# Transformer layer: soft-capped causal grouped-query attention, then a mixture-of-experts block

A Trainium2 kernel in raw Bass, and a series of changes to it. Each change is traced through the code, then its result is given.

`attention` gives each engine its own program, and the four compute engines run the same numbered steps: five steps per query head, ten opening steps, a loop over three rounds of `g` with 20 steps each, and a closing round. In a step PE issues the scores two steps ahead and weighs the values, ScalarE applies Tanh and Exp, VectorE splits probabilities into high and low parts (ScalarE writes the high part in steps 1 and 3 of a head) and sums them, and GpSimd applies the causal mask and computes inverse roots. The query norm (`sum_squares`, `mean_square`, `spread_rms`, `normalise_q`) and the softmax sums (`sum_keys`, the reciprocal, the spread of `inv_sum`, the `o_norm` product) share the PSUM banks `x_ps[b]`, one per half of the queries; the norms of heads -3, -1 and 1 use `o_ps` instead. Order between engines comes only from semaphores: `Signal.value(g, n)` is the count reached once event `n` of round `g` is done. `experts` then runs the expert layers on `resT` in the same style.

## The inputs

The reference program's inputs, by name, type and shape:

~~~text
L0_attn_x: float32 [1, 1024, 256]
L0_attn_wq: float32 [2048, 256]
L0_attn_wk: float32 [512, 256]
L0_attn_wv: float32 [512, 256]
L0_attn_wo: float32 [256, 2048]
L0_attn_q_gamma: float32 [128]
L0_attn_k_gamma: float32 [128]
L0_ffn_sw1: float32 [2, 256, 176]
L0_ffn_sb1: float32 [2, 176]
L0_ffn_sw2: float32 [2, 176, 256]
L0_ffn_sb2: float32 [2, 256]
L0_ffn_rw1: float32 [32, 256, 176]
L0_ffn_rb1: float32 [32, 176]
L0_ffn_rw2: float32 [32, 176, 256]
L0_ffn_rb2: float32 [32, 256]
L0_ffn_router_w: float32 [256, 32]
L0_ffn_router_b: float32 [32]
~~~

## The kernel

This version passes the check below. Parts that the changes do not touch are left out, as marked.

~~~python
from contextlib import ExitStack
import concourse.bass as bass
from concourse import mybir
F32 = mybir.dt.float32
F32R = mybir.dt.float32r
U32 = mybir.dt.uint32
ALU = mybir.AluOpType
ACT = mybir.ActivationFunctionType
AX = mybir.AxisListType
P = 128
T, D = 1024, 256
H, KVH, HD = 16, 4, 128
G = H // KVH
NT = T // P
DC = D // P
QB = 512
NB = T // QB
CAP, RMS_EPS, LN_EPS = 50.0, 1e-6, 1e-5
SCALE = HD ** -0.5
NE, NS, HID, TOPK = 32, 2, 176, 6
EROWS = P // NE
NROUTED = HID // EROWS
NSHARED = -(-NS * HID // P)
HEAD_STEPS = (
# ... lines 25 to 30 left out
STEP_WIDTH = (1024, 1024, 512, 1024, 1024)
STEP_MASKS = (((0, 1, 128), (512, 2, 128)), (), ((0, 2, 256),), (), ((0, 1, 128), (512, 2, 128)))
STEP_ADDS = (
# ... lines 34 to 39 left out
NSTEP = len(HEAD_STEPS)
STEPS = G * NSTEP
PAIRS = NB * G
HI_ON_ACT = (1, 3)
HALF = NT // NB
LOOP_START = 10
def last_step(p):
    return NSTEP * (p // NB) + (2, 4)[p % NB]
def pairs(n, lag, end):
    return [p for p in range(NB * end // NSTEP) if last_step(p) + lag == n]
def q_heads(n, lead, end):
    return [j for j in range(2, end // NSTEP) if NSTEP * j - lead == n]
def q_halves(n, leads, end):
    return [(j, b) for b in range(NB) for j in q_heads(n, leads[b], end)]
OUT_UNITS = [(b, d) for b in range(NB) for d in range(DC)]
OUT_STEP = 25
LOOP, LAST = 2 * STEPS, STEPS
def slots(uses):
    return {u: (i % 2, uses[i - 2] if i >= 2 else None) for i, u in enumerate(uses)}
def step_uses(n, end):
    uses = []
    if OUT_STEP <= n < OUT_STEP + len(OUT_UNITS):
        uses.append(("out", n - OUT_STEP))
    if n + 2 < end:
        uses.append(("scores", n + 2))
    uses += [("q", j) for j in q_heads(n, 10, end)]
    return uses
FIRST_USES = [u for k in range(KVH) for u in (("q", k - KVH), ("v", k))] + [("q", 0), ("q", 1), ("scores", 0), ("scores", 1)]
PLAN_FIRST = slots(FIRST_USES + [u for n in range(LOOP_START) for u in step_uses(n, LOOP)])
CARRIED = [("scores", LOOP_START), ("scores", LOOP_START + 1)]
PLAN_LOOP = slots(CARRIED + [u for n in range(LOOP_START, LOOP_START + STEPS) for u in step_uses(n, LOOP)])
PLAN_LAST = slots(CARRIED + [u for n in range(LOOP_START, LOOP_START + STEPS) for u in step_uses(n, LAST)])
# ... lines 72 to 74 left out
    def __init__(self, sem, per_round=1, credit=0, unit=1):
        self.sem, self.per_round, self.credit, self.unit = sem, per_round, credit, unit
    def value(self, g, n):
        return g * (self.per_round * self.unit) + (n + 1 + self.credit) * self.unit
def f32(ap):
    return ap.bitcast(F32)
def split3(stat_hi, stat_lo, move_hi, move_lo):
    return ((stat_hi, move_hi), (stat_lo, move_hi), (stat_hi, move_lo))
ADDS = [(h, i, a) for h in range(LOOP // NSTEP) for i in range(NSTEP) for a in STEP_ADDS[i]]
def last_add(n):
    return max(k for k, (h, i, _) in enumerate(ADDS) if NSTEP * h + i == n)
def attention(nc, kept, dram):
    resT, ident, minus_half = kept["resT"], kept["ident"], kept["minus_half"]
    with ExitStack() as ctx:
        def sb(name, shape, dt=F32):
            return ctx.enter_context(nc.sbuf_tensor(name, shape, dt))
        def signal(name, per_round=1, credit=0, unit=1):
            return Signal(ctx.enter_context(nc.semaphore(name)), per_round, credit, unit)
# ... lines 93 to 107 left out
        v_all = sb("v_all", [P, KVH, NT, HD])
        kT_hi, kT_lo = sb("kT_hi", [P, T], F32R), sb("kT_lo", [P, T], F32R)
        v_hi, v_lo = sb("v_hi", [P, NT, HD], F32R), sb("v_lo", [P, NT, HD], F32R)
        capped = sb("capped", [P, 2, 1024])
        prob = sb("prob", [P, 2, 1024])
        prob_hi, prob_lo = sb("prob_hi", [P, 2, 1024], F32R), sb("prob_lo", [P, 2, 1024], F32R)
        prob_sum = sb("prob_sum", [P, 2, NB, QB])
        inv_sum = sb("inv_sum", [P, NB, HALF])
        o_raw = sb("o_raw", [P, NB, QB])
        o_norm = sb("o_norm", [P, NB, QB])
        oT_hi, oT_lo = sb("oT_hi", [P, G, T], F32R), sb("oT_lo", [P, G, T], F32R)
        wkv_raw = [capped[:, n, :].rearrange("p (c k) -> p c k", c=DC) for n in range(2)]
        wkv_hi = [oT_hi[:, n, :].rearrange("p (c k) -> p c k", c=DC) for n in range(2)]
        wkv_lo = [oT_lo[:, n, :].rearrange("p (c k) -> p c k", c=DC) for n in range(2)]
        psum = ctx.enter_context(nc.psum_tensor("psum_attn", [P, 8, 512], F32))
# ... lines 123 to 125 left out
        def norm_ps(j, b):
            return (o_ps if j in (1, -1, -3) else x_ps)[b]
        def square_of(j):
            return prob[:, 0, :] if j in (1, -1, -3) else q_square[:]
        def raw_of(j):
            return prob[:, 1, :] if j in (1, -1, -3) else q_raw[:]
# ... lines 132 to 173 left out
        def hi_event(n):
            h, i = divmod(n, NSTEP)
            if i in HI_ON_ACT:
                return hi_act, h * len(HI_ON_ACT) + HI_ON_ACT.index(i)
            rest = [j for j in range(NSTEP) if j not in HI_ON_ACT]
            return hi_dve, h * len(rest) + rest.index(i)
        def mask_event(n):
            return 3 * (n // NSTEP) + (n % NSTEP) // 2
        def q_dst(j, b):
            return k_norm[:, j + KVH, b * QB:(b + 1) * QB] if j < 0 else q_norm[:, b, :]
        block = ctx.enter_context(nc.Block())
        @block.sync
        def _(sp):
            sp.dma_start(resT[:], dram["xT"]).then_inc(x_in.sem, 16)
            for n in range(2):
                sp.dma_start(wkv_raw[n], dram["wkv"][n]).then_inc(wkv_in[n].sem, 16)
# ... lines 190 to 199 left out
        def _(pool):
            nc.gpsimd.memset(ones[:], 1.0).then_inc(consts.sem, 1)
            nc.gpsimd.memset(minus_half[:], -0.5).then_inc(consts.sem, 1)
            nc.gpsimd.memset(ident[:], 0.0).then_inc(consts.sem, 1)
            nc.gpsimd.memset(causal[:], 1.0).then_inc(consts.sem, 1)
            pool.wait_ge(consts.sem, consts.value(0, 3))
            nc.gpsimd.affine_select(out=ident[:], in_=ident[:], compare_op=ALU.not_equal, fill=1.0, base=0,
                                    pattern=[[-1, P]], channel_multiplier=1).then_inc(consts.sem, 1)
            nc.gpsimd.affine_select(out=causal[:], in_=causal[:], compare_op=ALU.is_ge, fill=0.0, base=0,
                                    pattern=[[0, 2], [1, P]], channel_multiplier=-1).then_inc(consts.sem, 1)
            pool.wait_ge(consts.sem, consts.value(0, 5))
            def inverse_rms(g, j, b):
                pool.wait_ge(q_var_done.sem, q_var_done.value(g, NB * j + b))
                nc.gpsimd.tensor_tensor(q_rinv[:, b, :], q_var[:, b, :], minus_half[:, 0:HALF],
                                        ALU.pow).then_inc(q_rinv_done.sem, 1)
            def step(g, n, end):
                if n < end and STEP_MASKS[n % NSTEP]:
                    pool.wait_ge(exp_done.sem, exp_done.value(g, n))
                    for first, blocks, stride in STEP_MASKS[n % NSTEP]:
                        part = prob[:, n % 2, first:first + blocks * stride].rearrange(
                            "p (b c) -> p b c", b=blocks)[:, :, 0:P]
                        last = nc.gpsimd.tensor_tensor(part, part, causal[:, 0:blocks, :], ALU.mult)
                    last.then_inc(masked.sem, 1)
                for j, b in q_halves(n, (7, 5), end):
                    inverse_rms(g, j, b)
            for j in range(-KVH, 2):
                for b in range(NB):
                    inverse_rms(0, j, b)
            for n in range(LOOP_START):
                step(0, n, LOOP)
            with pool.Fori(0, KVH - 1) as g:
                for n in range(LOOP_START, LOOP_START + STEPS):
                    step(g, n, LOOP)
            for n in range(LOOP_START, LOOP_START + STEPS):
                step(KVH - 1, n, LAST)
        @block.scalar
        def _(act):
            act.wait_ge(x_in.sem, x_in.value(0, 0))
            nc.scalar.activation(xT_hi[:], resT[:], ACT.Copy).then_inc(x_hi_done.sem, 1)
            act.wait_ge(wkv_in[1].sem, wkv_in[1].value(0, 0))
            nc.scalar.activation(wkv_hi[1], wkv_raw[1], ACT.Copy).then_inc(wkv_hi_done[1].sem, 1)
            act.wait_ge(gammas_in.sem, gammas_in.value(0, 0))
            def wq_hi_half(g, r):
                act.wait_ge(wq_in.sem, wq_in.value(g, r))
                if r > 0:
                    act.wait_ge(q_projected.sem, q_projected.value(g, G * r - 1))
                nc.scalar.activation(wq_hi[:], wq_raw[:], ACT.Copy).then_inc(wq_hi_done.sem, 1)
            def k_hi(g, r, b):
                cols = slice(b * QB, (b + 1) * QB)
                src = k_norm[:, r, cols] if isinstance(g, int) and g == 0 and r == 0 else k_norm[:, bass.ds(g + r, 1), cols]
                nc.scalar.activation(kT_hi[:, cols], src, ACT.Copy).then_inc(k_hi_done.sem, 1)
            def v_hi_half(g, r, b):
                tiles = slice(b * HALF, (b + 1) * HALF)
                src = v_all[:, r, tiles, :] if isinstance(g, int) and g == 0 and r == 0 else v_all[:, bass.ds(g + r, 1), tiles, :]
                nc.scalar.activation(v_hi[:, tiles, :], src, ACT.Copy).then_inc(v_hi_done.sem, 1)
            def leave_slot(g, j, plan):
                s, _ = plan["q", j]
                act.wait_ge(q_projected.sem, q_projected.value(g, j))
                before = j - 2 if j < 2 else j - 1
                if before >= -KVH:
                    act.wait_ge(q_summed.sem, q_summed.value(g, NB * before + NB - 1))
                nc.scalar.activation(square_of(j), slot[s], ACT.Square).then_inc(q_squared.sem, 1)
                if before >= -KVH:
                    act.wait_ge(q_normed.sem, q_normed.value(g, NB * before + NB - 1))
                gamma = gammas[:, 1:2] if j < 0 else gammas[:, 0:1]
                nc.scalar.activation(raw_of(j), slot[s], ACT.Copy, scale=gamma).then_inc(q_copied.sem, 1)
            def q_hi(g, j, b):
                act.wait_ge(q_normed.sem, q_normed.value(g, NB * j + b))
                nc.scalar.activation(qT_hi[:, j % 2, b * QB:(b + 1) * QB], q_norm[:, b, :],
                                     ACT.Copy).then_inc(q_hi_done.sem, 1)
            def step(g, n, end, plan):
                if n == LOOP_START and end == LOOP:
                    wq_hi_half(g, 1)
                for j in q_heads(n, 7, end):
                    leave_slot(g, j, plan)
                if n < end:
                    s, w = n % 2, STEP_WIDTH[n % NSTEP]
                    act.wait_ge(scored.sem, scored.value(g, n))
                    nc.scalar.activation(capped[:, s, 0:w], slot[plan["scores", n][0]][:, 0:w], ACT.Tanh,
                                         scale=SCALE / CAP).then_inc(tanh_done.sem, 1)
                    act.wait_ge(tanh_done.sem, tanh_done.value(g, n))
                    if n >= 2:
                        act.wait_ge(added.sem, added.value(g, last_add(n - 2)))
                    nc.scalar.activation(prob[:, s, 0:w], capped[:, s, 0:w], ACT.Exp,
                                         scale=CAP).then_inc(exp_done.sem, 1)
                    if n % NSTEP in HI_ON_ACT:
                        act.wait_ge(exp_done.sem, exp_done.value(g, n))
                        if n >= 2:
                            act.wait_ge(weighted.sem, weighted.value(g, n - 2))
                        nc.scalar.activation(prob_hi[:, s, 0:w], prob[:, s, 0:w], ACT.Copy).then_inc(hi_act.sem, 1)
                if n in (STEPS - 2, STEPS - 1) and end == LOOP:
                    k_hi(g, 1, n - (STEPS - 2))
                if n in (STEPS, STEPS + 1) and end == LOOP:
                    act.wait_ge(weighted.sem, weighted.value(g, n - 2))
                    v_hi_half(g, 1, n - STEPS)
                for p in pairs(n, 2, end):
                    act.wait_ge(weighted.sem, weighted.value(g, last_step(p)))
                    if p >= NB:
                        act.wait_ge(o_normed.sem, o_normed.value(g, p - NB))
                    nc.scalar.activation(o_raw[:, p % NB, :], o_ps[p % NB], ACT.Copy).then_inc(o_copied.sem, 1)
                for j, b in q_halves(n, (4, 2), end):
                    q_hi(g, j, b)
                for p in pairs(n, 6, end):
                    h, b = divmod(p, NB)
                    act.wait_ge(o_normed.sem, o_normed.value(g, p))
                    if p >= PAIRS:
                        act.wait_ge(out_projected.sem, out_projected.value(g, DC * b + DC - 1))
                    nc.scalar.activation(oT_hi[:, h % G, b * QB:(b + 1) * QB], o_norm[:, b, :],
                                         ACT.Copy).then_inc(o_hi_done.sem, 1)
                if n == LOOP_START + 2:
                    act.wait_ge(wo_in.sem, wo_in.value(g, 0))
                    nc.scalar.activation(wo_hi[:], wo_raw[:], ACT.Copy).then_inc(wo_hi_done.sem, 1)
# ... lines 312 to 339 left out
        def _(dve):
            dve.sem_inc(wo_split.sem, 1)
            def lo(out, whole, hi):
                return nc.vector.tensor_tensor(out, whole, f32(hi), ALU.subtract)
            dve.wait_ge(wkv_in[0].sem, wkv_in[0].value(0, 0))
            nc.vector.tensor_copy(wkv_hi[0], wkv_raw[0]).then_inc(wkv_hi_done[0].sem, 1)
            dve.wait_ge(wkv_hi_done[0].sem, wkv_hi_done[0].value(0, 0))
            lo(wkv_lo[0], wkv_raw[0], wkv_hi[0]).then_inc(wkv_split[0].sem, 1)
            dve.wait_ge(x_hi_done.sem, x_hi_done.value(0, 0))
            lo(xT_lo[:], resT[:], xT_hi[:]).then_inc(x_lo_done.sem, 1)
            dve.wait_ge(wkv_hi_done[1].sem, wkv_hi_done[1].value(0, 0))
            lo(wkv_lo[1], wkv_raw[1], wkv_hi[1]).then_inc(wkv_split[1].sem, 1)
            def wq_lo_half(g, r):
                dve.wait_ge(wq_hi_done.sem, wq_hi_done.value(g, r))
                lo(wq_lo[:], wq_raw[:], wq_hi[:]).then_inc(wq_split.sem, 1)
            def k_lo(g, r, b):
                cols = slice(b * QB, (b + 1) * QB)
                src = k_norm[:, r, cols] if isinstance(g, int) and g == 0 and r == 0 else k_norm[:, bass.ds(g + r, 1), cols]
                dve.wait_ge(k_hi_done.sem, k_hi_done.value(g, NB * r + b))
                lo(kT_lo[:, cols], src, kT_hi[:, cols]).then_inc(k_split.sem, 1)
            def v_lo_half(g, r, b):
                tiles = slice(b * HALF, (b + 1) * HALF)
                src = v_all[:, r, tiles, :] if isinstance(g, int) and g == 0 and r == 0 else v_all[:, bass.ds(g + r, 1), tiles, :]
                dve.wait_ge(v_hi_done.sem, v_hi_done.value(g, NB * r + b))
                lo(v_lo[:, tiles, :], src, v_hi[:, tiles, :]).then_inc(v_split.sem, 1)
            def mean_square(g, j, b):
                dve.wait_ge(q_summed.sem, q_summed.value(g, NB * j + b))
                if j > -KVH:
                    dve.wait_ge(q_rinv_done.sem, q_rinv_done.value(g, NB * (j - 1) + b))
                nc.vector.tensor_scalar(q_var[:, b, :], norm_ps(j, b)[:, 0:HALF], 1.0 / HD, RMS_EPS, ALU.mult,
                                        ALU.add).then_inc(q_var_done.sem, 1)
            def normalise_q(g, j, b):
                dve.wait_ge(q_spread.sem, q_spread.value(g, NB * j + b))
                dve.wait_ge(q_copied.sem, q_copied.value(g, j))
                nc.vector.tensor_tensor(q_dst(j, b), raw_of(j)[:, b * QB:(b + 1) * QB], norm_ps(j, b),
                                        ALU.mult).then_inc(q_normed.sem, 1)
            def q_lo(g, j, b):
                dve.wait_ge(q_hi_done.sem, q_hi_done.value(g, NB * j + b))
                cols = slice(b * QB, (b + 1) * QB)
                lo(qT_lo[:, j % 2, cols], q_norm[:, b, :], qT_hi[:, j % 2, cols]).then_inc(q_split.sem, 1)
            def step(g, n, end, plan):
                if n == LOOP_START and end == LOOP:
                    wq_lo_half(g, 1)
                for p in pairs(n, 5, end):
                    b = p % NB
                    dve.wait_ge(spread.sem, spread.value(g, p))
                    dve.wait_ge(o_copied.sem, o_copied.value(g, p))
                    if p >= NB:
                        dve.wait_ge(o_hi_done.sem, o_hi_done.value(g, p - NB))
                    nc.vector.tensor_tensor(o_norm[:, b, :], o_raw[:, b, :], x_ps[b], ALU.mult).then_inc(o_normed.sem, 1)
                h, i = divmod(n, NSTEP)
                s, w = n % 2, STEP_WIDTH[i]
                if n < end:
                    if STEP_MASKS[i]:
                        dve.wait_ge(masked.sem, masked.value(g, mask_event(n)))
                    if n >= 2:
                        dve.wait_ge(weighted.sem, weighted.value(g, n - 2))
                    if i not in HI_ON_ACT:
                        nc.vector.tensor_copy(prob_hi[:, s, 0:w], prob[:, s, 0:w]).then_inc(hi_dve.sem, 1)
                    hi_done, event = hi_event(n)
                    dve.wait_ge(hi_done.sem, hi_done.value(g, event))
                    lo(prob_lo[:, s, 0:w], prob[:, s, 0:w], prob_hi[:, s, 0:w]).then_inc(prob_split.sem, 1)
                if n in (STEPS - 2, STEPS - 1) and end == LOOP:
                    k_lo(g, 1, n - (STEPS - 2))
                if OUT_STEP < n <= OUT_STEP + len(OUT_UNITS):
                    u = n - OUT_STEP - 1
                    b, d = OUT_UNITS[u]
                    cols = slice(b * QB, (b + 1) * QB)
                    dve.wait_ge(out_projected.sem, out_projected.value(g, u))
                    nc.vector.tensor_tensor(resT[:, d, cols], resT[:, d, cols], slot[plan["out", u][0]][:, 0:QB],
                                            ALU.add).then_inc(res_added.sem, 1)
                for j, b in q_halves(n, (6, 4), end):
                    normalise_q(g, j, b)
                for j, b in q_halves(n, (7, 5), end):
                    mean_square(g, j, b)
                if n < end:
                    for k, (head, at, (b, (c0, c1), first, second)) in enumerate(ADDS):
                        if NSTEP * head + at != n:
                            continue
                        to = prob_sum[:, h % 2, b, c0:c1]
                        one = prob[:, s, first:first + c1 - c0]
                        if second is None:
                            dve.wait_ge(added.sem, added.value(g, k - 1))
                            add = nc.vector.tensor_tensor(to, to, one, ALU.add)
                        else:
                            if h >= 2:
                                dve.wait_ge(sums_done.sem, sums_done.value(g, NB * (h - 2) + b))
                            if second == "copy":
                                add = nc.vector.tensor_copy(to, one)
                            else:
                                add = nc.vector.tensor_tensor(to, one, prob[:, s, second:second + c1 - c0], ALU.add)
                        add.then_inc(added.sem, 1)
                for p in pairs(n, 3, end):
                    dve.wait_ge(sums_done.sem, sums_done.value(g, p))
                    nc.vector.reciprocal(inv_sum[:, p % NB, :], x_ps[p % NB][:, 0:HALF]).then_inc(inv_done.sem, 1)
                for j, b in q_halves(n, (3, 2), end):
                    q_lo(g, j, b)
                for p in pairs(n, 7, end):
                    h, b = divmod(p, NB)
                    cols = slice(b * QB, (b + 1) * QB)
                    dve.wait_ge(o_hi_done.sem, o_hi_done.value(g, p))
                    lo(oT_lo[:, h % G, cols], o_norm[:, b, :], oT_hi[:, h % G, cols]).then_inc(o_split.sem, 1)
                if n in (STEPS, STEPS + 1) and end == LOOP:
                    v_lo_half(g, 1, n - STEPS)
                if n == LOOP_START + 3:
                    dve.wait_ge(wo_hi_done.sem, wo_hi_done.value(g, 0))
                    lo(wo_lo[:], wo_raw[:], wo_hi[:]).then_inc(wo_split.sem, 1)
            for j in range(-KVH, 2):
                for b in range(NB):
                    mean_square(0, j, b)
                if j == -KVH:
                    wq_lo_half(0, 0)
                for b in range(NB):
                    normalise_q(0, j, b)
                    if j >= 0:
                        q_lo(0, j, b)
                if j == -1:
                    for b in range(NB):
                        k_lo(0, 0, b)
                        v_lo_half(0, 0, b)
            for n in range(LOOP_START):
                step(0, n, LOOP, PLAN_FIRST)
# ... lines 462 to 467 left out
        def _(pe):
            pe.wait_ge(consts.sem, consts.value(0, 5))
            pe.wait_ge(x_lo_done.sem, x_lo_done.value(0, 0))
            def accumulate(out, passes, first=True, final=True):
                for j, (stationary, moving) in enumerate(passes):
                    mm = nc.tensor.matmul(out, stationary, moving, start=first and j == 0,
                                          stop=final and j == len(passes) - 1, skip_group_check=True)
                return mm
            def take_slot(g, use, plan):
                s, before = plan[use]
                if before is not None:
# ... lines 479 to 485 left out
                    else:
                        pe.wait_ge(res_added.sem, res_added.value(g, i))
                return slot[s]
            def project_q(g, j, plan):
                out = take_slot(g, ("q", j), plan)
                if j < 0:
                    w_hi, w_lo, head = wkv_hi[0], wkv_lo[0], slice((j + KVH) * HD, (j + KVH + 1) * HD)
                    pe.wait_ge(wkv_split[0].sem, wkv_split[0].value(0, 0))
                else:
                    w_hi, w_lo, head = wq_hi, wq_lo, slice(j % G * HD, (j % G + 1) * HD)
                    pe.wait_ge(wq_split.sem, wq_split.value(g, j // G))
                for b in range(NB):
                    cols = slice(b * QB, (b + 1) * QB)
                    mm = accumulate(out[:, cols], [x for c in range(DC) for x in split3(
                        w_hi[:, c, head], w_lo[:, c, head], xT_hi[:, c, cols], xT_lo[:, c, cols])])
                mm.then_inc(q_projected.sem, 1)
            def project_v(i):
                out = take_slot(0, ("v", i), PLAN_FIRST)
                pe.wait_ge(wkv_split[1].sem, wkv_split[1].value(0, 0))
                for t in range(2):
                    tok = slice((2 * i + t) * P, (2 * i + t + 1) * P)
                    mm = accumulate(out[:, t * 512:(t + 1) * 512], [x for c in range(DC) for x in split3(
                        xT_hi[:, c, tok], xT_lo[:, c, tok], wkv_hi[1][:, c, :], wkv_lo[1][:, c, :])])
                mm.then_inc(v_projected.sem, 1)
            def sum_squares(g, j, b):
                pe.wait_ge(q_squared.sem, q_squared.value(g, j))
                if j >= 3:
                    pe.wait_ge(o_normed.sem, o_normed.value(g, NB * (j - 3) + b))
                elif j > 1 - KVH:
                    pe.wait_ge(q_normed.sem, q_normed.value(g, NB * (j - 2) + b))
                for i in range(HALF):
                    tok = slice(b * QB + i * P, b * QB + (i + 1) * P)
                    mm = nc.tensor.matmul(norm_ps(j, b)[:, i:i + 1], square_of(j)[:, tok], ones[:, 0:1], start=True, stop=True)
                mm.then_inc(q_summed.sem, 1)
            def spread_columns(out, columns):
                for i in range(HALF):
                    mm = nc.tensor.transpose(out[:, i * P:(i + 1) * P], columns[:, i:i + 1].broadcast_to([P, P]), ident[:])
                return mm
            def spread_rms(g, j, b):
                pe.wait_ge(q_rinv_done.sem, q_rinv_done.value(g, NB * j + b))
                spread_columns(norm_ps(j, b), q_rinv[:, b, :]).then_inc(q_spread.sem, 1)
            def score(g, n, plan):
                h, i = divmod(n, NSTEP)
                out = take_slot(g, ("scores", n), plan)
                pe.wait_ge(q_split.sem, q_split.value(g, NB * h + (i >= 1)))
                if h % G == 0 and i in (0, 2):
                    pe.wait_ge(k_split.sem, k_split.value(g, NB * (h // G) + (i == 2)))
                for b, kt, col, w in HEAD_STEPS[i]:
                    keys = slice(kt * P, (kt + 1) * P)
                    queries = slice((b + 1) * QB - w, (b + 1) * QB)
                    mm = accumulate(out[:, col:col + w], split3(
                        kT_hi[:, keys], kT_lo[:, keys], qT_hi[:, h % 2, queries], qT_lo[:, h % 2, queries]))
                mm.then_inc(scored.sem, 1)
            def weigh(g, n):
                h, i = divmod(n, NSTEP)
                s = n % 2
                pe.wait_ge(prob_split.sem, prob_split.value(g, n))
                if h % G == 0 and i in (0, 2):
                    pe.wait_ge(v_split.sem, v_split.value(g, NB * (h // G) + (i == 2)))
                for b, kt, col, w in HEAD_STEPS[i]:
                    p = NB * h + b
                    if kt == 0:
                        if p >= NB:
                            pe.wait_ge(o_copied.sem, o_copied.value(g, p - NB))
                        else:
                            pe.wait_ge(q_normed.sem, q_normed.value(g, NB + b))
                    mm = accumulate(o_ps[b][:, QB - w:QB], split3(
                        v_hi[:, kt, :], v_lo[:, kt, :], prob_hi[:, s, col:col + w], prob_lo[:, s, col:col + w]),
                        first=kt == 0, final=n == last_step(p))
                mm.then_inc(weighted.sem, 1)
            def sum_keys(g, p, end):
                h, b = divmod(p, NB)
                pe.wait_ge(added.sem, added.value(g, last_add(last_step(p))))
                if h + 2 < end // NSTEP:
                    pe.wait_ge(q_normed.sem, q_normed.value(g, NB * (h + 2) + b))
                elif p >= NB:
                    pe.wait_ge(o_normed.sem, o_normed.value(g, p - NB))
                for i in range(HALF):
                    mm = nc.tensor.matmul(x_ps[b][:, i:i + 1], prob_sum[:, h % 2, b, i * P:(i + 1) * P], ones[:, 0:1],
                                          start=True, stop=True)
                mm.then_inc(sums_done.sem, 1)
            def project_out(g, u, plan):
                b, d = OUT_UNITS[u]
                out = take_slot(g, ("out", u), plan)
                pe.wait_ge(wo_split.sem, wo_split.value(g, 0))
                pe.wait_ge(o_split.sem, o_split.value(g, NB * (G - 1) + b))
                cols, feats = slice(b * QB, (b + 1) * QB), slice(d * P, (d + 1) * P)
                accumulate(out[:, 0:QB], [x for h in range(G) for x in split3(
                    wo_hi[:, h, feats], wo_lo[:, h, feats], oT_hi[:, h, cols], oT_lo[:, h, cols])]
                ).then_inc(out_projected.sem, 1)
            def step(g, n, end, plan):
                for kind, i in step_uses(n, end):
                    if kind == "out":
                        project_out(g, i, plan)
                    elif kind == "scores":
                        score(g, i, plan)
                    else:
                        project_q(g, i, plan)
                for j, b in q_halves(n, (7, 5), end):
                    spread_rms(g, j, b)
                for p in pairs(n, 2, end):
                    sum_keys(g, p, end)
                if n < end:
                    weigh(g, n)
                for j, b in q_halves(n, (9, 7), end):
                    sum_squares(g, j, b)
                for p in pairs(n, 3, end):
                    pe.wait_ge(inv_done.sem, inv_done.value(g, p))
                    spread_columns(x_ps[p % NB], inv_sum[:, p % NB, :]).then_inc(spread.sem, 1)
            for j in range(-KVH, 3):
                if j < 2:
                    project_q(0, j, PLAN_FIRST)
                if j > -KVH:
# ... lines 599 to 615 left out
def experts(nc, kept, dram):
    resT, ident, minus_half = kept["resT"], kept["ident"], kept["minus_half"]
    NSTEPS = NSHARED + 1 + NROUTED
    GATES = NSHARED
    FIRST, LAST = GATES + 3, NSTEPS - 2
    ROUNDS = (LAST - FIRST) // 2
    assert FIRST % 2 == 0 and (LAST - FIRST) % 2 == 0
    def w1_tile(step):
        assert step != GATES
        return step - 1 if step > GATES else step
    def w1_load(step):
        return sum(1 for x in range(step % 2, step, 2) if x != GATES)
    with ExitStack() as ctx:
        def sb(name, shape, dt=F32):
            return ctx.enter_context(nc.sbuf_tensor(name, shape, dt))
        def signal(name, per_round=1, credit=0, unit=1):
            return Signal(ctx.enter_context(nc.semaphore(name)), per_round, credit, unit)
# ... lines 633 to 668 left out
        psum = ctx.enter_context(nc.psum_tensor("psum_moe", [P, 8, 512], F32))
# ... lines 670 to 705 left out
        def _(sp):
            def load(g, step):
                s = step % 2
                if step != GATES:
                    if step >= 2:
                        before = step - 2 if step - 2 != GATES else step - 4
                        sp.wait_ge(w1_split.sem, w1_split.value(g, w1_tile(before)))
                    sp.dma_start(w1_raw[:, s], dram["w1"][2 * g + w1_tile(step)]).then_inc(w1_in[s].sem, 16)
                if step >= 2:
                    sp.wait_ge(w2_split.sem, w2_split.value(g, step - 2))
                sp.dma_start(w2_raw[:, s], dram["w2"][2 * g + step]).then_inc(w2_in[s].sem, 16)
            load(0, 0)
            load(0, 1)
            for to, of in ((router, "router"), (router_b, "router_b"), (b1, "b1"), (shared_b2, "shared_b2")):
                sp.dma_start(to[:], dram[of]).then_inc(small_in.sem, 16)
            for step in range(2, FIRST):
                load(0, step)
# ... lines 723 to 728 left out
            for b in range(NB):
                tiles = slice(b * HALF, (b + 1) * HALF)
                sp.wait_ge(normed.sem, normed.value(1, (b + 1) * HALF - 1))
                sp.dma_start(out[:, tiles, :], result[:, tiles, :]).then_inc(stored.sem, 16)
            sp.wait_ge(stored.sem, stored.value(0, NB - 1))
        @block.gpsimd
        def _(pool):
            nc.gpsimd.iota(expert_id[:], pattern=[[1, NE]], base=0, channel_multiplier=0,
                           allow_small_or_imprecise_dtypes=True).then_inc(expert_id_done.sem, 1)
            for k in range(2):
                pool.wait_ge(norm_var.sem, norm_var.value(k, 0))
                nc.gpsimd.tensor_tensor(rstd[:, k, :], var_eps[:, k, :], minus_half[:],
                                        ALU.pow).then_inc(norm_rstd.sem, 1)
        @block.scalar
        def _(act):
            for u in range(NB * DC):
# ... lines 745 to 747 left out
                act.wait_ge(x1_turned.sem, x1_turned.value(0, u))
                nc.scalar.activation(x1T_hi[:, d, cols], turned, ACT.Copy).then_inc(x1_hi_done.sem, 1)
                nc.scalar.activation(x1T[:, d, cols], turned, ACT.Copy).then_inc(x1_copied.sem, 1)
            act.wait_ge(small_in.sem, small_in.value(0, 3))
            def relu(g, step):
                s = step % 2
                act.wait_ge(upped.sem, upped.value(g, step))
                if step >= 2:
                    act.wait_ge(gate_done.sem, gate_done.value(g, step - 2))
                if step == GATES:
                    nc.scalar.activation(gatesT[:], slot[s], ACT.Copy).then_inc(relu_done.sem, 1)
                else:
                    t = w1_tile(step) if step < FIRST or step >= LAST + 1 else bass.ds(2 * g + w1_tile(step), 1)
                    bias = b1[:, t:t + 1] if isinstance(t, int) else b1[:, t]
                    nc.scalar.activation(hidden[:, s, :], slot[s], ACT.Relu, bias=bias).then_inc(relu_done.sem, 1)
            def hi(g, step):
                s = step % 2
                act.wait_ge(gate_done.sem, gate_done.value(g, step))
                if step >= 2:
                    act.wait_ge(downed.sem, downed.value(g, step - 2))
                nc.scalar.activation(h_hi[:, s, :], gated[:, s, :], ACT.Copy).then_inc(h_hi_done.sem, 1)
# ... lines 769 to 784 left out
        def _(dve):
            def statistics(k):
                for i in range(NT):
                    dve.wait_ge(norm_turned.sem, norm_turned.value(k, i | 1))
                    nc.vector.bn_stats(stats[:, k, i, :], norm_in[k][:, i, :]).then_inc(norm_stats.sem, 1)
                for i in range(NT):
                    dve.wait_ge(norm_stats.sem, norm_stats.value(k, i))
                    nc.vector.bn_aggr(mean_var[:, k, i, :], stats[:, k, i, :]).then_inc(norm_mean.sem, 1)
                dve.wait_ge(norm_mean.sem, norm_mean.value(k, NT - 1))
                nc.vector.tensor_scalar(var_eps[:, k, :], mean_var[:, k, :, 1], LN_EPS, None,
                                        ALU.add).then_inc(norm_var.sem, 1)
            def normalise(k, to):
                dve.wait_ge(norm_rstd.sem, norm_rstd.value(k, 0))
                for i in range(NT):
                    nc.vector.tensor_scalar(to[:, i, :], norm_in[k][:, i, :], mean_var[:, k, i, 0:1],
                                            rstd[:, k, i:i + 1], ALU.subtract, ALU.mult).then_inc(normed.sem, 1)
            def split_w1(g, step):
                s = step % 2
                t = w1_tile(step)
                dve.wait_ge(w1_in[s].sem, w1_in[s].value(g, w1_load(step)))
                if step >= 2:
                    dve.wait_ge(upped.sem, upped.value(g, step - 2))
                nc.vector.tensor_copy(w1_hi[:, s], w1_raw[:, s]).then_inc(w1_hi_done.sem, 1)
                dve.wait_ge(w1_hi_done.sem, w1_hi_done.value(g, t))
                nc.vector.tensor_tensor(w1_lo[:, s], w1_raw[:, s], f32(w1_hi[:, s]), ALU.subtract).then_inc(w1_split.sem, 1)
            def split_w2(g, step):
                s = step % 2
                dve.wait_ge(w2_in[s].sem, w2_in[s].value(g, step // 2))
                if step >= 2:
                    dve.wait_ge(downed.sem, downed.value(g, step - 2))
                nc.vector.tensor_copy(w2_hi[:, s], w2_raw[:, s]).then_inc(w2_hi_done.sem, 1)
                dve.wait_ge(w2_hi_done.sem, w2_hi_done.value(g, step))
                nc.vector.tensor_tensor(w2_lo[:, s], w2_raw[:, s], f32(w2_hi[:, s]), ALU.subtract).then_inc(w2_split.sem, 1)
            def hidden_step(g, step):
                s = step % 2
# ... lines 820 to 900 left out
            def turn_for_norm(k, src, i):
                tok = slice(i * P, (i + 1) * P)
                for d in range(DC):
                    mm = nc.tensor.transpose(norm_in[k][:, i, d * P:(d + 1) * P], src[:, d, tok], ident[:])
                mm.then_inc(norm_turned.sem, 1)
# ... lines 906 to 928 left out
            def down(g, step):
                s = step % 2
                pe.wait_ge(h_split.sem, h_split.value(g, step))
                for d in range(DC):
                    feats = slice(d * P, (d + 1) * P)
                    for b in range(NB):
                        cols = slice(b * QB, (b + 1) * QB)
                        for j, (stationary, moving) in enumerate(split3(
                                w2_hi[:, s, feats], w2_lo[:, s, feats], h_hi[:, s, cols], h_lo[:, s, cols])):
                            mm = nc.tensor.matmul(yT[d][b], stationary, moving, start=step == 0 and j == 0,
                                                  stop=step == NSTEPS - 1 and j == 2, skip_group_check=True)
                mm.then_inc(downed.sem, 1)
# ... lines 941 to 976 left out
def layer(nc, dram):
    with ExitStack() as ctx:
        kept = {
            "resT": ctx.enter_context(nc.sbuf_tensor("resT", [P, DC, T], F32)),
            "ident": ctx.enter_context(nc.sbuf_tensor("ident", [P, P], F32)),
            "minus_half": ctx.enter_context(nc.sbuf_tensor("minus_half", [P, NT], F32)),
        }
        attention(nc, kept, dram)
        experts(nc, kept, dram)
# ... lines 986 to 989 left out
    def by_round(w, rounds):
        return w.T.reshape(DC, P, rounds, -1).transpose(2, 1, 0, 3)
# ... lines 992 to 1012 left out
def kernel(**inputs):
# ... lines 1014 to 1018 left out
    for name, a in laid_out(inputs).items():
        arrays[f"in_{name}"] = np.ascontiguousarray(a)
        dram[name] = nc.dram_tensor(f"in_{name}", a.shape, F32, kind="ExternalInput").ap()
    dram["out"] = nc.dram_tensor("out_x", (T, D), F32, kind="ExternalOutput").ap()
# ... lines 1023 to 1026 left out
~~~

## The check

Each version is built for the chip and then run in the instruction-level simulator with its race detector on. The run must end, and the outputs must be finite and agree with the reference within bounds. A version can fail by a data race (a PSUM bank conflict among them), a semaphore race, a deadlock, NaN or inf, wrong values, a read of memory that it has not written, or a refusal by the build. The simulator fills memory that was never written with NaN and refuses most reads of bytes that still belong to an earlier tile.

## Change 1, to the kernel above

~~~diff
--- before.py
+++ after.py
@@ -111,7 +111,7 @@
         capped = sb("capped", [P, 2, 1024])
         prob = sb("prob", [P, 2, 1024])
         prob_hi, prob_lo = sb("prob_hi", [P, 2, 1024], F32R), sb("prob_lo", [P, 2, 1024], F32R)
-        prob_sum = sb("prob_sum", [P, 2, NB, QB])
+        prob_sum = sb("prob_sum", [P, NB, QB])
         inv_sum = sb("inv_sum", [P, NB, HALF])
         o_raw = sb("o_raw", [P, NB, QB])
         o_norm = sb("o_norm", [P, NB, QB])
@@ -282,13 +282,13 @@
                         act.wait_ge(added.sem, added.value(g, last_add(n - 2)))
                     nc.scalar.activation(prob[:, s, 0:w], capped[:, s, 0:w], ACT.Exp,
                                          scale=CAP).then_inc(exp_done.sem, 1)
+                    if n in (STEPS - 2, STEPS - 1) and end == LOOP:
+                        k_hi(g, 1, n - (STEPS - 2))
                     if n % NSTEP in HI_ON_ACT:
                         act.wait_ge(exp_done.sem, exp_done.value(g, n))
                         if n >= 2:
                             act.wait_ge(weighted.sem, weighted.value(g, n - 2))
                         nc.scalar.activation(prob_hi[:, s, 0:w], prob[:, s, 0:w], ACT.Copy).then_inc(hi_act.sem, 1)
-                if n in (STEPS - 2, STEPS - 1) and end == LOOP:
-                    k_hi(g, 1, n - (STEPS - 2))
                 if n in (STEPS, STEPS + 1) and end == LOOP:
                     act.wait_ge(weighted.sem, weighted.value(g, n - 2))
                     v_hi_half(g, 1, n - STEPS)
@@ -380,13 +380,8 @@
             def step(g, n, end, plan):
                 if n == LOOP_START and end == LOOP:
                     wq_lo_half(g, 1)
-                for p in pairs(n, 5, end):
-                    b = p % NB
-                    dve.wait_ge(spread.sem, spread.value(g, p))
-                    dve.wait_ge(o_copied.sem, o_copied.value(g, p))
-                    if p >= NB:
-                        dve.wait_ge(o_hi_done.sem, o_hi_done.value(g, p - NB))
-                    nc.vector.tensor_tensor(o_norm[:, b, :], o_raw[:, b, :], x_ps[b], ALU.mult).then_inc(o_normed.sem, 1)
+                if n in (STEPS - 2, STEPS - 1) and end == LOOP:
+                    k_lo(g, 1, n - (STEPS - 2))
                 h, i = divmod(n, NSTEP)
                 s, w = n % 2, STEP_WIDTH[i]
                 if n < end:
@@ -399,8 +394,6 @@
                     hi_done, event = hi_event(n)
                     dve.wait_ge(hi_done.sem, hi_done.value(g, event))
                     lo(prob_lo[:, s, 0:w], prob[:, s, 0:w], prob_hi[:, s, 0:w]).then_inc(prob_split.sem, 1)
-                if n in (STEPS - 2, STEPS - 1) and end == LOOP:
-                    k_lo(g, 1, n - (STEPS - 2))
                 if OUT_STEP < n <= OUT_STEP + len(OUT_UNITS):
                     u = n - OUT_STEP - 1
                     b, d = OUT_UNITS[u]
@@ -412,27 +405,34 @@
                     normalise_q(g, j, b)
                 for j, b in q_halves(n, (7, 5), end):
                     mean_square(g, j, b)
+                for p in pairs(n, 3, end):
+                    dve.wait_ge(sums_done.sem, sums_done.value(g, p))
+                    nc.vector.reciprocal(inv_sum[:, p % NB, :], x_ps[p % NB][:, 0:HALF]).then_inc(inv_done.sem, 1)
+                for p in pairs(n, 4, end):
+                    b = p % NB
+                    dve.wait_ge(spread.sem, spread.value(g, p))
+                    dve.wait_ge(o_copied.sem, o_copied.value(g, p))
+                    if p >= NB:
+                        dve.wait_ge(o_hi_done.sem, o_hi_done.value(g, p - NB))
+                    nc.vector.tensor_tensor(o_norm[:, b, :], o_raw[:, b, :], x_ps[b], ALU.mult).then_inc(o_normed.sem, 1)
                 if n < end:
                     for k, (head, at, (b, (c0, c1), first, second)) in enumerate(ADDS):
                         if NSTEP * head + at != n:
                             continue
-                        to = prob_sum[:, h % 2, b, c0:c1]
+                        to = prob_sum[:, b, c0:c1]
                         one = prob[:, s, first:first + c1 - c0]
                         if second is None:
                             dve.wait_ge(added.sem, added.value(g, k - 1))
                             add = nc.vector.tensor_tensor(to, to, one, ALU.add)
                         else:
-                            if h >= 2:
-                                dve.wait_ge(sums_done.sem, sums_done.value(g, NB * (h - 2) + b))
+                            if h >= 1:
+                                dve.wait_ge(sums_done.sem, sums_done.value(g, NB * (h - 1) + b))
                             if second == "copy":
                                 add = nc.vector.tensor_copy(to, one)
                             else:
                                 add = nc.vector.tensor_tensor(to, one, prob[:, s, second:second + c1 - c0], ALU.add)
                         add.then_inc(added.sem, 1)
-                for p in pairs(n, 3, end):
-                    dve.wait_ge(sums_done.sem, sums_done.value(g, p))
-                    nc.vector.reciprocal(inv_sum[:, p % NB, :], x_ps[p % NB][:, 0:HALF]).then_inc(inv_done.sem, 1)
-                for j, b in q_halves(n, (3, 2), end):
+                for j, b in q_halves(n, (3, 1), end):
                     q_lo(g, j, b)
                 for p in pairs(n, 7, end):
                     h, b = divmod(p, NB)
@@ -561,7 +561,7 @@
                 elif p >= NB:
                     pe.wait_ge(o_normed.sem, o_normed.value(g, p - NB))
                 for i in range(HALF):
-                    mm = nc.tensor.matmul(x_ps[b][:, i:i + 1], prob_sum[:, h % 2, b, i * P:(i + 1) * P], ones[:, 0:1],
+                    mm = nc.tensor.matmul(x_ps[b][:, i:i + 1], prob_sum[:, b, i * P:(i + 1) * P], ones[:, 0:1],
                                           start=True, stop=True)
                 mm.then_inc(sums_done.sem, 1)
             def project_out(g, u, plan):
@@ -581,15 +581,15 @@
                         score(g, i, plan)
                     else:
                         project_q(g, i, plan)
-                for j, b in q_halves(n, (7, 5), end):
-                    spread_rms(g, j, b)
-                for p in pairs(n, 2, end):
-                    sum_keys(g, p, end)
                 if n < end:
                     weigh(g, n)
                 for j, b in q_halves(n, (9, 7), end):
                     sum_squares(g, j, b)
-                for p in pairs(n, 3, end):
+                for j, b in q_halves(n, (8, 6), end):
+                    spread_rms(g, j, b)
+                for p in pairs(n, 1, end):
+                    sum_keys(g, p, end)
+                for p in pairs(n, 2, end):
                     pe.wait_ge(inv_done.sem, inv_done.value(g, p))
                     spread_columns(x_ps[p % NB], inv_sum[:, p % NB, :]).then_inc(spread.sem, 1)
             for j in range(-KVH, 3):
~~~

The change keeps one copy of `prob_sum` instead of two, moves `sum_keys`, `spread_rms`, the spread of `inv_sum` and the `o_norm` product to other steps, and issues `k_hi` and `k_lo` earlier. Two things are to be checked: whether the waits on `sums_done`, `q_normed` and `inv_done` can all be met in the new order, and whether each use of `x_ps` ends before the next overwrites it.

`sum_keys` of head h, half 1, now stands in PE step 5h+5 and waits on `q_normed` of head h+2, half 1, given in vector step 5h+6. The first add of head h+1, half 1, waits on this `sums_done`. Half 1's four unmasked tiles of 512 columns fill steps 1 and 3, where `STEP_MASKS` is empty, and `score` at `i == 0` waits on `q_split` for half 0 alone, so step 0 holds only half 0. That add falls in step 5h+6, behind `normalise_q`, which needs `spread_rms` of PE step 5h+4. Half 0 meets its waits in vector steps 5h+4 and 5h+5. `inv_done` for PE steps 5h+4 and 5h+6 comes from vector steps 5h+5 and 5h+7, whose scores PE issued in steps 5h+3 and 5h+5. `k_lo`, at the start of vector steps 18 and 19, waits for a ScalarE copy behind the Exp of that step, whose scores PE issued two steps before. `q_lo` of half 1, now in vector step 5j-1, needs nothing from PE step 5j-1, whose score waits on it. Every wait can be met.

PE writes `x_ps[0]` in steps 5h+1, 5h+2, 5h+3, 5h+4 and 5h+6, and `x_ps[1]` two steps later each: `sum_squares`, `spread_rms`, `sum_keys`, spread, next `sum_squares`. The later four wait on `q_rinv_done`, `q_normed`, `inv_done` and `o_normed`, each following the preceding vector read. No use is overwritten early.

Verdict: it passes the check.

Result: the version passed the check.

## Change 2, to the kernel above

This one passes the check and is taken as given; some later changes start from it.

~~~diff
--- before.py
+++ after.py
@@ -212,6 +212,12 @@
                 pool.wait_ge(q_var_done.sem, q_var_done.value(g, NB * j + b))
                 nc.gpsimd.tensor_tensor(q_rinv[:, b, :], q_var[:, b, :], minus_half[:, 0:HALF],
                                         ALU.pow).then_inc(q_rinv_done.sem, 1)
+            def lo(out, whole, hi):
+                return nc.gpsimd.tensor_tensor(out, whole, f32(hi), ALU.subtract)
+            def q_lo(g, j, b):
+                pool.wait_ge(q_hi_done.sem, q_hi_done.value(g, NB * j + b))
+                cols = slice(b * QB, (b + 1) * QB)
+                lo(qT_lo[:, j % 2, cols], q_norm[:, b, :], qT_hi[:, j % 2, cols]).then_inc(q_split.sem, 1)
             def step(g, n, end):
                 if n < end and STEP_MASKS[n % NSTEP]:
                     pool.wait_ge(exp_done.sem, exp_done.value(g, n))
~~~

## Change 3, on top of change 2

~~~diff
--- before.py
+++ after.py
@@ -207,7 +207,7 @@
                                     pattern=[[-1, P]], channel_multiplier=1).then_inc(consts.sem, 1)
             nc.gpsimd.affine_select(out=causal[:], in_=causal[:], compare_op=ALU.is_ge, fill=0.0, base=0,
                                     pattern=[[0, 2], [1, P]], channel_multiplier=-1).then_inc(consts.sem, 1)
-            pool.wait_ge(consts.sem, consts.value(0, 5))
+            pool.wait_ge(consts.sem, consts.value(0, 4))
             def inverse_rms(g, j, b):
                 pool.wait_ge(q_var_done.sem, q_var_done.value(g, NB * j + b))
                 nc.gpsimd.tensor_tensor(q_rinv[:, b, :], q_var[:, b, :], minus_half[:, 0:HALF],
~~~

The change lowers the last wait on `consts` in the GpSimd program from `consts.value(0, 5)` to `consts.value(0, 4)`. Two things are to be checked: whether the `affine_select` that writes `causal` has finished before `step` multiplies `prob` by `causal`, and whether the memset of `minus_half` has finished before `inverse_rms` reads it.

Six GpSimd instructions raise `consts` by one each: four memsets, then two `affine_select`s, the one writing `causal` last. `consts.value(0, 4)` is 5, so GpSimd may pass the lowered wait with that select unfinished. The PE program begins with `pe.wait_ge(consts.sem, consts.value(0, 5))`, which asks for 6. `step` multiplies by `causal` after `pool.wait_ge(exp_done.sem, exp_done.value(g, n))`. That Exp follows the Tanh of the same step, which waits on `scored`, raised by a PE matmul. The multiply thus comes after the select through PE and ScalarE.

The memset of `minus_half` is one of the first four. `pool.wait_ge(consts.sem, consts.value(0, 3))` asks for 4 when only the memsets have been issued, so all four are complete there, and `inverse_rms` is issued later. The Trainium skill's page on the GPSIMD engine says consecutive Pool instructions are no barrier between its cores; here a completion count, and not program order, carries both orders.

Verdict: it passes the check.

Result: the version passed the check.

## Change 4, on top of change 2

~~~diff
--- before.py
+++ after.py
@@ -228,9 +228,19 @@
                     last.then_inc(masked.sem, 1)
                 for j, b in q_halves(n, (7, 5), end):
                     inverse_rms(g, j, b)
+                for j, b in q_halves(n, (3, 2), end):
+                    q_lo(g, j, b)
+                for p in pairs(n, 7, end):
+                    h, b = divmod(p, NB)
+                    cols = slice(b * QB, (b + 1) * QB)
+                    pool.wait_ge(o_hi_done.sem, o_hi_done.value(g, p))
+                    lo(oT_lo[:, h % G, cols], o_norm[:, b, :], oT_hi[:, h % G, cols]).then_inc(o_split.sem, 1)
             for j in range(-KVH, 2):
                 for b in range(NB):
                     inverse_rms(0, j, b)
+            for j in range(2):
+                for b in range(NB):
+                    q_lo(0, j, b)
             for n in range(LOOP_START):
                 step(0, n, LOOP)
             with pool.Fori(0, KVH - 1) as g:
@@ -377,22 +387,31 @@
             def normalise_q(g, j, b):
                 dve.wait_ge(q_spread.sem, q_spread.value(g, NB * j + b))
                 dve.wait_ge(q_copied.sem, q_copied.value(g, j))
+                if j > 0:
+                    dve.wait_ge(q_split.sem, q_split.value(g, NB * (j - 1) + b))
                 nc.vector.tensor_tensor(q_dst(j, b), raw_of(j)[:, b * QB:(b + 1) * QB], norm_ps(j, b),
                                         ALU.mult).then_inc(q_normed.sem, 1)
-            def q_lo(g, j, b):
-                dve.wait_ge(q_hi_done.sem, q_hi_done.value(g, NB * j + b))
-                cols = slice(b * QB, (b + 1) * QB)
-                lo(qT_lo[:, j % 2, cols], q_norm[:, b, :], qT_hi[:, j % 2, cols]).then_inc(q_split.sem, 1)
             def step(g, n, end, plan):
                 if n == LOOP_START and end == LOOP:
                     wq_lo_half(g, 1)
+                if OUT_STEP < n <= OUT_STEP + len(OUT_UNITS):
+                    u = n - OUT_STEP - 1
+                    b, d = OUT_UNITS[u]
+                    cols = slice(b * QB, (b + 1) * QB)
+                    dve.wait_ge(out_projected.sem, out_projected.value(g, u))
+                    nc.vector.tensor_tensor(resT[:, d, cols], resT[:, d, cols], slot[plan["out", u][0]][:, 0:QB],
+                                            ALU.add).then_inc(res_added.sem, 1)
+                for j, b in q_halves(n, (6, 4), end):
+                    normalise_q(g, j, b)
                 for p in pairs(n, 5, end):
                     b = p % NB
                     dve.wait_ge(spread.sem, spread.value(g, p))
                     dve.wait_ge(o_copied.sem, o_copied.value(g, p))
                     if p >= NB:
-                        dve.wait_ge(o_hi_done.sem, o_hi_done.value(g, p - NB))
+                        dve.wait_ge(o_split.sem, o_split.value(g, p - NB))
                     nc.vector.tensor_tensor(o_norm[:, b, :], o_raw[:, b, :], x_ps[b], ALU.mult).then_inc(o_normed.sem, 1)
+                for j, b in q_halves(n, (7, 5), end):
+                    mean_square(g, j, b)
                 h, i = divmod(n, NSTEP)
                 s, w = n % 2, STEP_WIDTH[i]
                 if n < end:
@@ -414,8 +433,6 @@
                     dve.wait_ge(out_projected.sem, out_projected.value(g, u))
                     nc.vector.tensor_tensor(resT[:, d, cols], resT[:, d, cols], slot[plan["out", u][0]][:, 0:QB],
                                             ALU.add).then_inc(res_added.sem, 1)
-                for j, b in q_halves(n, (6, 4), end):
-                    normalise_q(g, j, b)
                 for j, b in q_halves(n, (7, 5), end):
                     mean_square(g, j, b)
                 if n < end:
@@ -438,13 +455,6 @@
                 for p in pairs(n, 3, end):
                     dve.wait_ge(sums_done.sem, sums_done.value(g, p))
                     nc.vector.reciprocal(inv_sum[:, p % NB, :], x_ps[p % NB][:, 0:HALF]).then_inc(inv_done.sem, 1)
-                for j, b in q_halves(n, (3, 2), end):
-                    q_lo(g, j, b)
-                for p in pairs(n, 7, end):
-                    h, b = divmod(p, NB)
-                    cols = slice(b * QB, (b + 1) * QB)
-                    dve.wait_ge(o_hi_done.sem, o_hi_done.value(g, p))
-                    lo(oT_lo[:, h % G, cols], o_norm[:, b, :], oT_hi[:, h % G, cols]).then_inc(o_split.sem, 1)
                 if n in (STEPS, STEPS + 1) and end == LOOP:
                     v_lo_half(g, 1, n - STEPS)
                 if n == LOOP_START + 3:
@@ -457,8 +467,6 @@
                     wq_lo_half(0, 0)
                 for b in range(NB):
                     normalise_q(0, j, b)
-                    if j >= 0:
-                        q_lo(0, j, b)
                 if j == -1:
                     for b in range(NB):
                         k_lo(0, 0, b)
~~~

The change moves the subtractions that write `qT_lo` and `oT_lo` to GpSimd, and edits the order and waits of the vector engine's `step`. Two things are to be checked: whether `q_norm` and `o_norm` are overwritten only after GpSimd has read them, and whether each `resT` addition and each `mean_square` is issued as often as `res_added` and `q_var_done` assume.

GpSimd's `q_lo` reads `q_norm[:, b, :]` and raises `q_split`; its loop over `pairs(n, 7, end)` reads `o_norm` and raises `o_split`. `normalise_q` waits on `q_split` of head `j - 1` for `j > 0`, and the `o_norm` product waits on `o_split.value(g, p - NB)`. Both overwrites follow GpSimd's reads.

The vector `step` now has two loops calling `mean_square` over `q_halves(n, (7, 5), end)`. At n = 3 both take head 2, half 0. The first raises `q_var_done`, GpSimd answers with `q_rinv_done`, and `spread_rms`, in PE step 3, writes all of `x_ps[0]`. The second call waits on `q_summed` of head 2 and `q_rinv_done` of head 1, both already met. Between the calls stand waits on `weighted` of step 1 and `hi_done` of step 3, neither of which follows that spread.

So a vector read and a PE write meet unordered in one 2 KiB bank, which the Trainium skill's PSUM page calls a collision returning wrong data. The `resT` addition is also issued twice, but only from n = 26, so the bank is hit first.

Verdict: it fails with a data race.

Result: the version failed with a data race.

~~~text
PsumBankConflict: PSUM bank conflict (core 0): DVE READ(psum_attn) and the earlier PE WRITE(psum_attn) both use PSUM bank 6, partitions 0-31, and nothing orders them: the earlier instruction is PE instruction #301 and engine DVE is only synchronized with PE instructions through #274. Two engines may not access one 2048-byte PSUM bank within the same 32-partition quadrant at the same time, reads included and whether or not their bytes overlap (here partitions 0-127 on PE and 0-127 on DVE): the bank is one single-ported RAM per partition and the hardware does not arbitrate. On trn2 the NEFF runs to completion and NRT reports TRAINIUM_NC_ERROR_TYPE_PSUM_COLLISION (NRT_EXEC_COMPLETED_WITH_ERR, code 1004), a colliding read can return corrupted data and a colliding Activation or DVE write is mostly dropped; measured for every pairing of a PE write, an Activation read or write and a DVE read or write in one block, clean across quadrants and across banks. Order the two with a semaphore wait, or put them on different banks. (neuron-cc's scheduler fences such pairs, in a pass concourse does not run; Tile serializes the accesses to each PSUM bank.)
[cut]
~~~

## Change 5, on top of change 1

~~~diff
--- before.py
+++ after.py
@@ -364,8 +364,6 @@
                 lo(v_lo[:, tiles, :], src, v_hi[:, tiles, :]).then_inc(v_split.sem, 1)
             def mean_square(g, j, b):
                 dve.wait_ge(q_summed.sem, q_summed.value(g, NB * j + b))
-                if j > -KVH:
-                    dve.wait_ge(q_rinv_done.sem, q_rinv_done.value(g, NB * (j - 1) + b))
                 nc.vector.tensor_scalar(q_var[:, b, :], norm_ps(j, b)[:, 0:HALF], 1.0 / HD, RMS_EPS, ALU.mult,
                                         ALU.add).then_inc(q_var_done.sem, 1)
             def normalise_q(g, j, b):
~~~

The change removes from `mean_square` the wait on `q_rinv_done` for the previous head's half. Two things are to be checked: whether `inverse_rms` has finished reading `q_var[:, b, :]` for head `j - 1` before `mean_square` writes it for head `j` in the opening loop, and whether the same order holds in every `step`, including from one round of `g` to the next.

In the opening loop the vector engine issues, for each `j`, `mean_square(0, j, b)` for both halves and then `normalise_q(0, j, b)` for both. `normalise_q` waits on `q_spread`, raised by `spread_rms`, which begins with a wait on `q_rinv_done` for the same head and half. GpSimd raises that count with the instruction that reads `q_var[:, b, :]`. The vector queue is strict FIFO, as the Trainium skill's PSUM page states, so `mean_square` for `j` stands behind the read for `j - 1`.

In `step` the leads are (6, 4) for `normalise_q` and (7, 5) for `mean_square`. Head j-1 is normalised in steps 5j-11 and 5j-9, and head j's `mean_square` comes in steps 5j-7 and 5j-5, so the same chain orders them; head 2 follows the opening's head 1.

A loop round starts with head 3, half 1, at n = 10 and head 4, half 0, at n = 13. Their predecessors were normalised at n = 26 and n = 29 of the round before, or in steps 6 and 9 before the first round. The order crosses rounds too.

Verdict: it passes the check.

Result: the version passed the check.
